# A change to a kernel

A Trainium2 kernel in raw Bass. Each change is traced through the code before it is run; then its result is given, and at the end why.

## The inputs

The reference program's inputs, by name, type and shape:

~~~text
x: float32 [32, 128, 1024]
ctx_4096: float32 [32, 128, 1024]
L0_attn_attn_qkvw: float32 [1024, 3072]
L0_attn_attn_qkvb: float32 [3072]
L0_attn_attn_ow: float32 [1024, 1024]
L0_attn_attn_ob: float32 [1024]
L0_ffn_weight: float32 [1024, 1024]
L0_ffn_bias: float32 [1024]
~~~

## The kernel

This version passes the check below. Parts that the changes do not touch are left out, as marked.

~~~python
from contextlib import ExitStack
import concourse.bass as bass
from concourse import mybir
F32 = mybir.dt.float32
F16 = mybir.dt.float16
I32 = mybir.dt.int32
ALU = mybir.AluOpType
ACT = mybir.ActivationFunctionType
AX = mybir.AxisListType
ABSMAX = bass.bass_isa.ReduceOp.absmax
P = 128
NBATCH, S, H = 32, 128, 1024
HEADS = 32
HD = H // HEADS
KT = H // P
GB = 2
NG = NBATCH // GB
GT = GB * S
QUADS = HEADS // 4
CW = 256
NC_QKV = 3 * H // CW
V_CHUNK = 2 * H // CW
HI, LO = 0, 1
PRODUCTS = ((HI, HI), (LO, HI), (HI, LO))
LN_EPS = 1e-5
XN_SCALE = 64.0
TOP = 2.0 ** 14
TINY = 2.0 ** -60
RSQRT_SEED = float(0x5F3759DF)
EXPONENT_BITS = 0x7F800000
ATT_SCALE = float(HD) ** -0.5
OUTLIER = 6.0
STACK = 3 * HD
STACK_INC = 4 * 16
ROUND = 1.5 * 2.0 ** 23
SLOTS = 4 + QUADS
SCORES_LAG, RECIP_LAG, PV_LAG, CTX_LAG = 3, 4, 5, 6
def wait(eng, sem, value):
    if isinstance(value, int) and value <= 0:
        return
    eng.wait_ge(sem, value)
def settle(eng, shared):
    eng.sem_inc(shared["settled"], 1)
class Steps:
    def __init__(self, eng, sem, base=0):
        self.eng, self.sem, self.base, self.n = eng, sem, base, 0
    def __call__(self, ins):
        ins.then_inc(self.sem, 1)
        self.n += 1
        self.eng.wait_ge(self.sem, self.base + self.n)
def rsqrt_newton(v, step, var, eps_var, y, tmp, after):
    step(v.tensor_scalar(eps_var, var, LN_EPS, None, ALU.add))
    step(v.tensor_scalar(y.bitcast(I32), eps_var.bitcast(I32), -0.5, RSQRT_SEED, ALU.mult, ALU.add))
    for n in range(3):
        step(v.tensor_tensor(tmp, y, y, ALU.mult))
        step(v.scalar_tensor_tensor(out=tmp, in0=tmp, scalar=-0.5, in1=eps_var, op0=ALU.mult, op1=ALU.mult))
        ins = v.scalar_tensor_tensor(out=y, in0=tmp, scalar=1.5, in1=y, op0=ALU.add, op1=ALU.mult)
        step(ins) if n < 2 else after(ins)
RSQRT_STEPS = 11
def phase1(nc, sb, pb, sem, dram, shared):
    x_d, w_d, b_d, ctx_d = dram["x"], dram["qkvw"], dram["qkvb"], dram["attn_ctx"]
    bounce, wo_d = dram["qk_bounce"], dram["ow"]
    fw_d, fq_d, fs_d = dram["fw"], dram["ffn_q"], dram["ffn_scb"]
    ident = shared["ident"]
    omax = shared["wo_max"]
    w = sb("qkv_w", [P, 2, KT, 3 * H], F16)
    stage = sb("w_stage", [P, 2, KT, CW], F32)
    xg = sb("x_group", [P, GB, H], F32)
    xT = [sb(f"xnT{i}", [P, 2, KT, GT], F16) for i in range(2)]
    vv = [sb(f"v{i}", [P, GB, H], F32) for i in range(2)]
    qk32 = sb("qk32", [P, 2, GT], F32)
    qks = sb("qk_parts", [P, 2, 2, GT], F16)
    qst = sb("q_stack", [P, 4, 4, GT], F16)
    kst = sb("k_stack", [P, 4, 4, GT], F16)
    probs = sb("probs", [P, 2, GB, 4, S], F32)
    pT = sb("probsT", [P, GB, 4, S], F32)
    cT = sb("ctxT", [P, GB, 2, KT, S], F16)
    vbias = sb("v_bias", [P, H], F32)
    bcol = sb("qkv_bias_cols", [P, 3 * KT], F32)
    bscaled = sb("qk_bias_scaled", [P, 2 * KT], F32)
    bmax = sb("bias_max", [P, 2, NC_QKV], F32)
    wmax = sb("w_max", [P, 2, NC_QKV], F32)
    wsc = sb("w_scales", [P, 8, NC_QKV], F32)
    escale = sb("exp_scale", [P, 2, 4], F32)
    vsc = sb("ctx_scale", [P, 4], F32)
    stats = sb("ln1_stats", [P, GB, 2, 6], F32)
    mv = sb("ln1_mean_var", [P, GB, 2], F32)
    nwt = sb("ln1_newton", [P, 4, GB], F32)
    mx = sb("score_max", [P, 2, GB, 4], F32)
    negm = sb("neg_max", [P, 2, GB, 4], F32)
    sums = sb("prob_sums", [P, 2, GB, 4], F32)
    rsum = sb("prob_recips", [P, 2, GB, 4], F32)
    acc = [pb(f"acc{i}", [P, 512], F32) for i in range(2)]
    sc_ps = [pb(f"scores{i}", [P, 4, S], F32) for i in range(2)]
    pT_ps = [pb(f"probsT_ps{i}", [P, 4, S], F32) for i in range(2)]
    pv_ps = pb("pv_ps", [P, GB, S], F32)
    xT_ps = pb("xT_ps", [P, GT], F32)
    w_in = [sem("w_in0"), sem("w_in1")]
    bias_in = sem("bias_in")
    x_in = sem("x_in")
    w_absmax = sem("w_absmax")
    w_allmax = sem("w_allmax")
    b_absmax = sem("b_absmax")
    b_allmax = sem("b_allmax")
    w_scaled = sem("w_scaled")
    w_hi = sem("w_hi")
    w_lo = sem("w_lo")
    scale_steps = sem("scale_steps")
    ln_stats = sem("ln1_stats_done")
    ln_steps = sem("ln1_steps")
    ln_coef = sem("ln1_coef")
    xn_ready = sem("xn_ready")
    xT_tr = sem("xT_transposed")
    xT_hi = sem("xT_hi")
    xT_lo = sem("xT_lo")
    v_ready = sem("v_acc_ready")
    qk_ready = sem("qk_acc_ready")
    v_evac = sem("v_evac")
    qk_evac = sem("qk_evac")
    qk_split = sem("qk_split")
    bounce_out = [sem("q_bounce_out"), sem("k_bounce_out")]
    stack_in = [sem(f"stack_in{i}") for i in range(4)]
    scores_ready = sem("scores_ready")
    max_done = sem("max_done")
    negm_ready = sem("negm_ready")
    exp_done = sem("exp_done")
    recip_done = sem("recip_done")
    norm_done = sem("norm_done")
    pT_ready = sem("pT_ready")
    pT_evac = sem("pT_evac")
    pv_ready = sem("pv_ready")
    ctx_hi = sem("ctx_hi")
    ctx_lo = sem("ctx_lo")
    ctx_out = sem("ctx_out")
    wo_cols_in = [sem("wo_cols_in0"), sem("wo_cols_in1")]
    wo_absmax = sem("wo_absmax")
    wo_allmax = sem("wo_allmax")
    wo_steps = sem("wo_steps")
    fw_in = [sem("ffn_w_in0"), sem("ffn_w_in1")]
    fw_steps = sem("ffn_w_steps")
    fw_rounded = sem("ffn_w_plus_round")
    fq_ready = sem("ffn_q_ready")
    fq_out = [sem("ffn_q_out0"), sem("ffn_q_out1")]
    scb_ready = sem("ffn_scb_ready")
    scb = sb("scb", [P, 3, KT], F32)
    wo_scaled = shared["wo_scaled"]
    order = [8, 9, 0, 4, 1, 5, 10, 11, 2, 6, 3, 7]
    assert sorted(order) == list(range(NC_QKV)) and V_CHUNK == 8
    at = {c: n for n, c in enumerate(order)}
    early = 2
    late = {0: (2, 3), **{s: (s + 3,) for s in range(1, NC_QKV - 3)}}
    fw = [xg[:, i, :] for i in range(2)]
    fq = [xT[0][:, i, 0:4, :].rearrange("p a b -> p (a b)") for i in range(2)]
    wo_load = {4: 0, 6: 1, 10: 2, 11: 3}
    def quad_at(g, s, lag, first, tail=False):
        at_slot = s - lag
        if at_slot < 0:
            if first:
                return None
            g, at_slot = g - 1, at_slot + SLOTS
        elif tail:
            return None
        return (g, 2 * (at_slot // 3) + at_slot % 3 - 1) if at_slot % 3 else None
    def acc_of(s, n):
        return acc[(5 * (s // 3) + (0, 1, 3)[s % 3] + n) % 2]
    def sp_chunk(sp, n):
        c = order[n]
        if n >= 2:
            sp.wait_ge(w_lo, n - 1)
            sp.wait_ge(w_hi, n - 1)
        sp.dma_start(stage[:, n % 2, :, :], w_d[:, c * CW:(c + 1) * CW].rearrange("(k p) n -> p k n", p=P)
                     ).then_inc(w_in[n % 2], 16)
    def sp_x(sp, g):
        sp.dma_start(xg[:, :, :], x_d[bass.ds(g * GB, GB)].rearrange("b s h -> s b h")).then_inc(x_in, 16)
    def sp_slot(sp, g, par, s, first, last):
# ... lines 176 to 201 left out
        if last and s in wo_load:
            n = wo_load[s]
            if n == 0:
                sp.wait_ge(w_lo, NC_QKV)
                sp.wait_ge(w_hi, NC_QKV)
            if n >= 2:
                sp.wait_ge(wo_absmax, n - 1)
            sp.dma_start(stage[:, n % 2, :, :], wo_d[:, n * CW:(n + 1) * CW].rearrange("(k p) n -> p k n", p=P)
                         ).then_inc(wo_cols_in[n % 2], 16)
        if quad_at(g, s, 1, first):
# ... lines 212 to 214 left out
    def sp_bounce(sp, quad, n):
# ... lines 216 to 220 left out
        settle(sp, shared)
        for part in (HI, LO):
            sp.dma_start(room[part].rearrange("d h t -> h d t"), qks[:, n, part, :]).then_inc(bounce_out[n], 16)
        sp.wait_ge(bounce_out[n], 32 * (8 * g + j + 1))
        settle(sp, shared)
        pair = HD * (1 - n)
        single = 2 * HD * n
        sp.dma_start(stack[pair:pair + 2 * HD, j % 4, :, :], room.rearrange("r d h t -> (r d) h t")
                     ).then_inc(stack_in[j % 4], 16)
        sp.dma_start(stack[single:single + HD, j % 4, :, :], room[HI]).then_inc(stack_in[j % 4], 16)
    def sp_ctx(sp, g):
        sp.wait_ge(ctx_lo, 8 * (g + 1))
        settle(sp, shared)
        sp.wait_ge(ctx_hi, 8 * (g + 1))
        settle(sp, shared)
        for b in range(GB):
            sp.dma_start(ctx_d[bass.ds(g * GB + b, 1)].rearrange("a p c k s -> p (a c) k s"),
                         cT[:, b, :, :, :]).then_inc(ctx_out, 16)
    def sync(sp):
        sp_x(sp, 0)
        sp_chunk(sp, 0)
        with nc.allow_non_contiguous_dma(reason="3072 biases, once"):
            sp.dma_start(bcol[:, :], b_d.rearrange("(j p) -> p j", p=P)).then_inc(bias_in, 16)
        sp.dma_start(vbias[:, :], b_d[2 * H:3 * H].rearrange("(a n) -> a n", a=1).to_broadcast([P, H])
                     ).then_inc(bias_in, 16)
        for n in range(1, early):
            sp_chunk(sp, n)
        def group(g, par, first=False, last=False):
            for s in range(SLOTS):
                sp_slot(sp, g, par, s, first, last)
        group(0, 0, first=True)
        with sp.Fori(0, NG // 2 - 1) as i:
            group(2 * i + 1, 1)
            group(2 * i + 2, 0)
        group(NG - 1, 1, last=True)
        sp_bounce(sp, (NG - 1, QUADS - 1), 1)
        sp.wait_ge(qk_ready, 16 * NG)
        shared["load_wo"](sp)
        sp_ctx(sp, NG - 1)
        sp.wait_ge(fq_out[0], 16 * (KT // 2 + 1))
        sp.wait_ge(fq_out[1], 16 * (KT // 2))
        sp.wait_ge(ctx_out, 32 * NG)
        settle(sp, shared)
    def gpsimd(po):
        po.wait_ge(b_absmax, 1)
        nc.gpsimd.partition_all_reduce(bmax[:, 1, :], bmax[:, 0, :], P, ABSMAX).then_inc(b_allmax, 1)
        def chunk(n):
            c = order[n]
            po.wait_ge(w_absmax, n + 1)
            nc.gpsimd.partition_all_reduce(wmax[:, 1, c:c + 1], wmax[:, 0, c:c + 1], P, ABSMAX
                                           ).then_inc(w_allmax, 1)
        def slot(g, s, first=False, tail=False):
            if first:
                for n in late.get(s, ()):
                    chunk(n)
            if quad_at(g, s, RECIP_LAG, first, tail):
                gq, j = quad_at(g, s, RECIP_LAG, first, tail)
                po.wait_ge(recip_done, 8 * gq + j + 1)
                for b in range(GB):
                    nc.gpsimd.tensor_tensor(
                        probs[:, j % 2, b, :, :], probs[:, j % 2, b, :, :],
                        rsum[:, j % 2, b, :].rearrange("p (h a) -> p h a", a=1).to_broadcast([P, 4, S]),
                        ALU.mult).then_inc(norm_done, 1)
            if tail and s == 0:
                po.wait_ge(wo_absmax, 4)
                nc.gpsimd.partition_all_reduce(omax[:, 4:8], omax[:, 0:4], P, ABSMAX).then_inc(wo_allmax, 1)
        for n in range(early):
            chunk(n)
        for s in range(SLOTS):
            slot(0, s, first=True)
        with po.Fori(1, NG) as g:
            for s in range(SLOTS):
                slot(g, s)
        for s in range(RECIP_LAG):
            slot(NG, s, tail=True)
    def scalar(ac):
        def chunk(n):
            c = order[n]
            ac.wait_ge(w_scaled, n + 1)
            nc.scalar.activation(w[:, HI, :, c * CW:(c + 1) * CW], stage[:, n % 2, :, :], ACT.Copy,
                                 scale=wsc[:, 0, c:c + 1]).then_inc(w_hi, 1)
        def normalise(g):
            ac.wait_ge(ln_coef, g + 1)
            for b in range(GB):
                nc.scalar.activation(xg[:, b, :], xg[:, b, :], ACT.Identity, scale=nwt[:, 2, b:b + 1],
                                     bias=nwt[:, 3, b:b + 1]).then_inc(xn_ready, 1)
        def xt_hi(g, par, kt):
            ac.wait_ge(xT_tr, 8 * g + kt + 1)
            nc.scalar.activation(xT[par][:, HI, kt, :], xT_ps[:, :], ACT.Copy).then_inc(xT_hi, 1)
        def evac(quad, n):
            gq, j = quad
            bank = acc_of(3 * (j // 2) + 1 + j % 2, n)
            ac.wait_ge(qk_ready, 16 * gq + 2 * j + n + 1)
            wait(ac, qk_split, 32 * gq + 4 * (j - 1) + 2 * n + 2)
            jj = n * KT + j
            c = jj // 2
            nc.scalar.activation(qk32[:, n, :], bank[:, 0:GT], ACT.Identity,
                                 scale=wsc[:, 5, c:c + 1], bias=bscaled[:, jj:jj + 1]).then_inc(qk_evac, 1)
        def exps(quad, b):
            gq, j = quad
            unit = 16 * gq + 2 * j + b
            ac.wait_ge(negm_ready, unit + 1)
            wait(ac, pT_ready, unit - 4 + 1)
            for h in range(4):
                ins = nc.scalar.activation(
                    probs[:, j % 2, b, h, :], sc_ps[b][:, h, :], ACT.Exp,
                    bias=negm[:, j % 2, b, h:h + 1], scale=escale[:, 0, j // 2:j // 2 + 1],
                    accum_out=sums[:, j % 2, b, h:h + 1])
            ins.then_inc(exp_done, 1)
        def slot(g, par, s, first, last, tail=False):
            def quad(lag):
                return quad_at(g, s, lag, first, tail)
            if quad(1):
                evac(quad(1), 1)
            if quad(CTX_LAG):
                gq, j = quad(CTX_LAG)
                ac.wait_ge(pv_ready, 8 * gq + j + 1)
                if j == 0:
                    wait(ac, ctx_out, 32 * gq)
                nc.scalar.activation(cT[:, :, HI, j, :], pv_ps[:, :, :], ACT.Copy, scale=vsc[:, 2:3]
                                     ).then_inc(ctx_hi, 1)
            if s == 3 and not last:
                normalise(g + 1)
            if last and not tail and 0 <= s - 2 < KT:
                n = s - 2
                ac.wait_ge(fw_rounded, n + 1)
                if n >= 2:
                    ac.wait_ge(fq_out[n % 2], 16 * (n // 2))
                nc.scalar.activation(fq[n % 2], fw[n % 2], ACT.Copy, bias=-ROUND).then_inc(fq_ready, 1)
            if quad(0):
                evac(quad(0), 0)
            if quad(SCORES_LAG):
                exps(quad(SCORES_LAG), 0)
            if s >= 4 and not last:
                xt_hi(g + 1, 1 - par, s - 4)
            if quad(SCORES_LAG):
                exps(quad(SCORES_LAG), 1)
            if first:
                for n in late.get(s, ()):
                    chunk(n)
        normalise(0)
        for kt in range(KT):
            xt_hi(0, 0, kt)
        for n in range(early):
            chunk(n)
        for s in range(SLOTS):
            slot(0, 0, s, True, False)
        with ac.Fori(0, NG // 2 - 1) as i:
            for s in range(SLOTS):
                slot(2 * i + 1, 1, s, False, False)
            for s in range(SLOTS):
                slot(2 * i + 2, 0, s, False, False)
        for s in range(SLOTS):
            slot(NG - 1, 1, s, False, True)
        for s in range(CTX_LAG):
            slot(NG, 0, s, False, True, tail=True)
    def vector(ve):
        v = nc.vector
        step = Steps(ve, scale_steps)
        def pow2(out, in_):
            step(v.tensor_scalar(out, in_, TINY, None, ALU.max))
            step(v.tensor_scalar(out.bitcast(I32), out.bitcast(I32), EXPONENT_BITS, None, ALU.bitwise_and))
        def chunk_max(n):
            c = order[n]
            ve.wait_ge(w_in[n % 2], 16 * (n // 2 + 1))
            v.tensor_reduce(wmax[:, 0, c:c + 1], stage[:, n % 2, :, :], AX.XY, ALU.max, apply_absolute_value=True).then_inc(w_absmax, 1)
        def chunk(n):
            c = order[n]
            def col(i):
                return wsc[:, i, c:c + 1]
            ve.wait_ge(w_allmax, n + 1)
            pow2(col(1), wmax[:, 1, c:c + 1])
            step(v.reciprocal(col(0), col(1)))
            v.tensor_scalar(col(0), col(0), TOP, None, ALU.mult).then_inc(w_scaled, 1)
            step(v.tensor_scalar(col(2), col(1), 1.0 / (TOP * XN_SCALE), None, ALU.mult))
            if n == 0:
                ve.wait_ge(b_allmax, 1)
            step(v.tensor_scalar(col(3), wmax[:, 1, c:c + 1], float(H), bmax[:, 1, c:c + 1], ALU.mult, ALU.add))
            pow2(col(3), col(3))
            if c < V_CHUNK:
                step(v.reciprocal(col(4), col(3)))
                step(v.tensor_scalar(col(4), col(4), TOP, None, ALU.mult))
                step(v.tensor_scalar(col(5), col(2), col(4), None, ALU.mult))
                step(v.tensor_scalar(bscaled[:, 2 * c:2 * c + 2], bcol[:, 2 * c:2 * c + 2], col(4), None, ALU.mult))
            if 4 <= c < V_CHUNK:
                i = c - 4
                for sign in range(2):
                    factor = ATT_SCALE / TOP ** 2 * (1 - 2 * sign)
                    step(v.tensor_scalar(escale[:, sign, i:i + 1], wsc[:, 3, i:i + 1], col(3), factor,
                                         ALU.mult, ALU.mult))
            if n == at[NC_QKV - 1]:
                step(v.tensor_reduce(vsc[:, 0:1], wsc[:, 3, V_CHUNK:], AX.X, ALU.max))
                step(v.reciprocal(vsc[:, 1:2], vsc[:, 0:1]))
                step(v.tensor_scalar(vsc[:, 2:3], vsc[:, 1:2], TOP, None, ALU.mult))
                step(v.tensor_scalar(shared["ctx_unscale"][:, 0:1], vsc[:, 0:1], 1.0 / TOP, None, ALU.mult))
            ve.wait_ge(w_hi, n + 1)
            v.scalar_tensor_tensor(out=w[:, LO, :, c * CW:(c + 1) * CW], in0=stage[:, n % 2, :, :],
                                   scalar=col(0), in1=w[:, HI, :, c * CW:(c + 1) * CW],
                                   op0=ALU.mult, op1=ALU.subtract).then_inc(w_lo, 1)
        def wo_scales():
            st = Steps(ve, wo_steps)
            ve.wait_ge(wo_allmax, 1)
            st(v.tensor_reduce(omax[:, 8:9], omax[:, 4:8], AX.X, ALU.max))
            st(v.tensor_scalar(omax[:, 9:10], omax[:, 8:9], TINY, None, ALU.max))
            st(v.tensor_scalar(omax[:, 9:10].bitcast(I32), omax[:, 9:10].bitcast(I32), EXPONENT_BITS, None,
                               ALU.bitwise_and))
            st(v.reciprocal(omax[:, 10:11], omax[:, 9:10]))
            st(v.tensor_scalar(omax[:, 12:13], omax[:, 9:10], shared["ctx_unscale"][:, 0:1], 1.0 / TOP,
                               ALU.mult, ALU.mult))
            v.tensor_scalar(omax[:, 11:12], omax[:, 10:11], TOP, None, ALU.mult).then_inc(wo_scaled, 1)
        def ln_batch(g, b):
            ve.wait_ge(x_in, 16 * (g + 1))
            settle(ve, shared)
            for i in range(2):
                v.bn_stats(stats[:, b, i, :], xg[:, b, 512 * i:512 * (i + 1)]).then_inc(ln_stats, 1)
        ln_ops = GB + RSQRT_STEPS + 1
        def ln_coefs(g):
            ve.wait_ge(ln_stats, 4 * (g + 1))
            st = Steps(ve, ln_steps, ln_ops * g)
            for b in range(GB):
                settle(ve, shared)
                st(v.bn_aggr(mv[:, b, :], stats[:, b, :, :].rearrange("p a c -> p (a c)")))
            rsqrt_newton(v, st, mv[:, :, 1], nwt[:, 0, :], nwt[:, 1, :], nwt[:, 2, :], st)
            st(v.tensor_scalar(nwt[:, 2, :], nwt[:, 1, :], XN_SCALE, None, ALU.mult))
            v.scalar_tensor_tensor(out=nwt[:, 3, :], in0=mv[:, :, 0], scalar=-1.0, in1=nwt[:, 2, :],
                                   op0=ALU.mult, op1=ALU.mult).then_inc(ln_coef, 1)
            assert st.n == ln_ops, st.n
        def xt_lo(g, par, kt):
            ve.wait_ge(xT_hi, 8 * g + kt + 1)
            v.tensor_tensor(xT[par][:, LO, kt, :], xT_ps[:, :], xT[par][:, HI, kt, :], ALU.subtract
                            ).then_inc(xT_lo, 1)
        def split(quad, n):
            gq, j = quad
            ve.wait_ge(qk_evac, 16 * gq + 2 * j + n + 1)
            wait(ve, bounce_out[n], 32 * (8 * gq + j))
            v.tensor_copy(qks[:, n, HI, :], qk32[:, n, :]).then_inc(qk_split, 1)
            ve.wait_ge(qk_split, 32 * gq + 4 * j + 2 * n + 1)
            v.tensor_tensor(qks[:, n, LO, :], qk32[:, n, :], qks[:, n, HI, :], ALU.subtract
                            ).then_inc(qk_split, 1)
        def slot(g, par, s, first, last, tail=False):
            def quad(lag):
                return quad_at(g, s, lag, first, tail)
            if first and s in late:
                chunk_max(late[s][0])
# ... lines 465 to 470 left out
            if quad(CTX_LAG):
                gq, j = quad(CTX_LAG)
                ve.wait_ge(ctx_hi, 8 * gq + j + 1)
                v.scalar_tensor_tensor(out=cT[:, :, LO, j, :], in0=pv_ps[:, :, :], scalar=vsc[:, 2:3],
                                       in1=cT[:, :, HI, j, :], op0=ALU.mult, op1=ALU.subtract
                                       ).then_inc(ctx_lo, 1)
            if quad(1):
                split(quad(1), 1)
            if quad(RECIP_LAG):
                gq, j = quad(RECIP_LAG)
                ve.wait_ge(exp_done, 16 * gq + 2 * j + 2)
                v.reciprocal(rsum[:, j % 2, :, :], sums[:, j % 2, :, :]).then_inc(recip_done, 1)
            if s == 3 and not last:
                ln_coefs(g + 1)
            if quad(SCORES_LAG):
                gq, j = quad(SCORES_LAG)
                for b in range(GB):
                    unit = 16 * gq + 2 * j + b
                    ve.wait_ge(scores_ready, unit + 1)
                    v.tensor_reduce(mx[:, j % 2, b, :], sc_ps[b][:, :, :], AX.X, ALU.max).then_inc(max_done, 1)
                    ve.wait_ge(max_done, unit + 1)
                    v.tensor_scalar(negm[:, j % 2, b, :], mx[:, j % 2, b, :],
                                    escale[:, 1, j // 2:j // 2 + 1], None, ALU.mult).then_inc(negm_ready, 1)
            if quad(0):
                split(quad(0), 0)
# ... lines 496 to 500 left out
            if last and not tail and 0 <= s - 1 < KT:
                n = s - 1
                ve.wait_ge(fw_in[n % 2], 16 * (n // 2 + 1))
                st = Steps(ve, fw_steps, 5 * n)
                st(v.tensor_reduce(scb[:, 0, n:n + 1], fw[n % 2], AX.X, ALU.max, apply_absolute_value=True))
                st(v.tensor_scalar(scb[:, 1, n:n + 1], scb[:, 0, n:n + 1], 1e-8, None, ALU.max))
                st(v.reciprocal(scb[:, 1, n:n + 1], scb[:, 1, n:n + 1]))
                st(v.tensor_scalar(scb[:, 1, n:n + 1], scb[:, 1, n:n + 1], 127.0, None, ALU.mult))
                st(v.tensor_scalar(fw[n % 2], fw[n % 2], scb[:, 1, n:n + 1], ROUND, ALU.mult, ALU.add))
                v.tensor_scalar(fw[n % 2], fw[n % 2], ROUND + 127.0, ROUND - 127.0, ALU.min, ALU.max
                                ).then_inc(fw_rounded, 1)
                if n == KT - 1:
                    v.tensor_scalar(scb[:, 2, :], scb[:, 0, :], 1.0 / 127.0, None, ALU.mult).then_inc(scb_ready, 1)
            if (last and not tail and s >= 9) or (tail and s == 0):
                n = 3 if tail else s - 9
                ve.wait_ge(wo_cols_in[n % 2], 16 * (n // 2 + 1))
                v.tensor_reduce(omax[:, n:n + 1], stage[:, n % 2, :, :], AX.XY, ALU.max,
                                apply_absolute_value=True).then_inc(wo_absmax, 1)
            if tail and s == 2:
                wo_scales()
            if s % 3 == 0 and not tail:
                b, half = s // 3 % 2, s // 6
                ve.wait_ge(v_ready, 4 * g + s // 3 + 1)
                for i in range(2):
                    c = V_CHUNK + 2 * half + i
                    cols = slice(half * 512 + i * CW, half * 512 + (i + 1) * CW)
                    ins = v.scalar_tensor_tensor(out=vv[par][:, b, cols], in0=acc_of(s, 0)[:, i * CW:(i + 1) * CW],
                                                 scalar=wsc[:, 2, c:c + 1], in1=vbias[:, cols],
                                                 op0=ALU.mult, op1=ALU.add)
                ins.then_inc(v_evac, 1)
            if first:
# ... lines 532 to 535 left out
        ve.wait_ge(bias_in, 32)
        v.tensor_reduce(bmax[:, 0, :], bcol[:, :].rearrange("p (c j) -> p c j", j=2), AX.X, ALU.max, apply_absolute_value=True
                        ).then_inc(b_absmax, 1)
        for b in range(GB):
# ... lines 540 to 558 left out
    def tensor(pe):
        t = nc.tensor
        def transpose_x(g, kt):
            pe.wait_ge(xn_ready, GB * (g + 1))
            wait(pe, xT_lo, 8 * g + kt)
            for b in range(GB):
                ins = t.transpose(xT_ps[:, b * S:(b + 1) * S], xg[:, b, kt * P:(kt + 1) * P], ident[:, :])
            ins.then_inc(xT_tr, 1)
        def v_half_unit(g, par, s, n, first):
            b, half = s // 3 % 2, s // 6
            if n == 0:
                wait(pe, qk_evac, 16 * g + 4 * (s // 3) - 1)
                if first:
                    pe.wait_ge(w_lo, at[V_CHUNK + 2 * half + 1] + 1)
            for kt in range(4 * n, 4 * n + 4):
                for xp, wp in PRODUCTS:
# ... lines 575 to 579 left out
        def qk_unit(g, par, s, n, first):
# ... lines 581 to 585 left out
            if first:
                pe.wait_ge(w_lo, at[n * 4 + j // 2] + 1)
            col = n * H + j * P
            for kt in range(KT):
                for xp, wp in PRODUCTS:
                    ins = t.matmul(acc_of(s, n)[:, 0:GT], w[:, wp, kt, col:col + P], xT[par][:, xp, kt, :],
                                   start=(kt == 0 and xp == wp), stop=(kt == KT - 1 and wp == LO))
            ins.then_inc(qk_ready, 1)
        def unit(g, par, s, n, first):
            if s % 3 == 0:
                v_half_unit(g, par, s, n, first)
            else:
                qk_unit(g, par, s, n, first)
        def slot(g, par, s, first, last, tail=False):
            def quad(lag):
                return quad_at(g, s, lag, first, tail)
            if quad(PV_LAG):
                gq, j = quad(PV_LAG)
                for b in range(GB):
                    pe.wait_ge(norm_done, 16 * gq + 2 * j + b + 1)
                    wait(pe, pT_evac, 16 * gq + 2 * j + b - 1)
                    for h in range(4):
                        ins = t.transpose(pT_ps[b][:, h, :], probs[:, j % 2, b, h, :], ident[:, :])
                    ins.then_inc(pT_ready, 1)
            if not tail:
                if s == 0:
                    pe.wait_ge(xT_lo, 8 * (g + 1))
                    pe.wait_ge(xT_hi, 8 * (g + 1))
                unit(g, par, s, 0, first)
            if quad(SCORES_LAG):
                gq, j = quad(SCORES_LAG)
                pe.wait_ge(stack_in[j % 4], STACK_INC * (2 * gq + j // 4 + 1))
                for b in range(GB):
                    wait(pe, exp_done, 16 * gq + 2 * j + b - 1)
                    tok = slice(b * S, (b + 1) * S)
                    for h in range(4):
                        ins = t.matmul(sc_ps[b][:, h, :], qst[0:STACK, j % 4, h, tok], kst[0:STACK, j % 4, h, tok],
                                       start=True, stop=True)
                    ins.then_inc(scores_ready, 1)
            if quad(PV_LAG):
                gq, j = quad(PV_LAG)
                pq = par if s >= PV_LAG else 1 - par
                wait(pe, ctx_lo, 8 * gq + j)
                pe.wait_ge(v_evac, 4 * gq + 2 + 2 * (j // 4))
                for b in range(GB):
                    pe.wait_ge(pT_evac, 16 * gq + 2 * j + b + 1)
                    for h in range(4):
                        head = 4 * j + h
                        ins = t.matmul(pv_ps[h * HD:(h + 1) * HD, b, :], vv[pq][:, b, head * HD:(head + 1) * HD],
                                       pT[:, b, h, :], start=True, stop=True, skip_group_check=True)
                ins.then_inc(pv_ready, 1)
            if s >= 4 and not last:
                transpose_x(g + 1, s - 4)
            if not tail:
                unit(g, par, s, 1, first)
# ... lines 641 to 652 left out
        for s in range(PV_LAG):
            slot(NG, 0, s, False, True, tail=True)
    return {"sync": sync, "gpsimd": gpsimd, "scalar": scalar, "vector": vector, "tensor": tensor}
def phase2(nc, sb, pb, sem, dram, shared):
    x_d, c4_d, ctx_d, wo_d, ob_d = dram["x"], dram["ctx"], dram["attn_ctx"], dram["ow"], dram["ob"]
# ... lines 658 to 713 left out
    def bounds(n, i, par):
        if not isinstance(n, int):
            return True, True, True
        return n < NBATCH, 1 <= n <= NBATCH, n >= 2
    def rounds(eng, body):
        for n in (0, 1):
            body(n, n // 2, n % 2)
        with eng.Fori(1, NBATCH // 2) as i:
            body(2 * i, i, 0)
            body(2 * i + 1, i, 1)
        for n in (NBATCH, NBATCH + 1):
            body(n, n // 2, n % 2)
    def prev(i, par):
        return i if par else i - 1
    def load_wo(sp):
        for kt in range(0, KT, 2):
            sp.dma_start(stage[:, kt:kt + 2, :], wo_d[kt * P:(kt + 2) * P, :].rearrange("(k p) n -> p k n", p=P)
                         ).then_inc(wo_in, 16)
    shared["load_wo"] = load_wo
    def sync(sp):
        entered(sp)
        sp.dma_start(obias[:, :], ob_d.rearrange("(a n) -> a n", a=1).to_broadcast([P, H])).then_inc(ob_in, 16)
        def load_cin(n, i, par):
            wait(sp, a_ready, 2 * n - 2)
            settle(sp, shared)
            sp.dma_start(cin[par][:, :, :, :], ctx_d[bass.ds(n, 1)].rearrange("a p c k s -> p (a c) k s")
                         ).then_inc(cin_in[par], 16)
        def body(n, i, par):
            is0, is1, is2 = bounds(n, i, par)
            if not is0:
                return
            if not (isinstance(n, int) and n == 0):
                load_cin(n, i, par)
            wait(sp, x1_done, 2 * n - 2)
            settle(sp, shared)
            sp.dma_start(xin[par][:, :], x_d[bass.ds(n, 1)].rearrange("a s h -> s (a h)")).then_inc(x_in[par], 16)
            wait(sp, d_ready, n - 1)
            settle(sp, shared)
            sp.dma_start(c4[par][:, :], c4_d[bass.ds(n, 1)].rearrange("a s h -> s (a h)")).then_inc(c4_in[par], 16)
        load_cin(0, 0, 0)
        rounds(sp, body)
    def gpsimd(po):
        entered(po)
        po.wait_ge(ob_in, 16)
        def body(n, i, par):
            if not bounds(n, i, par)[0]:
                return
            po.wait_ge(x_in[par], 16 * i + 16)
            nc.gpsimd.tensor_tensor(xin[par][:, :], xin[par][:, :], obias[:, :], ALU.add).then_inc(xb_ready, 1)
        rounds(po, body)
    def scalar(ac):
        entered(ac)
        ac.wait_ge(wo_scaled, 1)
        ac.wait_ge(wo_in, 16 * (KT // 2))
        for kt in range(KT):
            nc.scalar.activation(wo[:, HI, kt, :], stage[:, kt, :], ACT.Copy, scale=omax[:, 11:12]).then_inc(wo_hi, 1)
        def evac(n, par, use, dst):
            ac.wait_ge(t_ready[0], 2 * n - 1 + use)
            wait(ac, c_ready, n - 1)
            nc.scalar.activation(dst[:, 0:4, :], t_ps[0][:, :, :], ACT.Copy).then_inc(t_evac[0], 1)
        def body(n, i, par):
            is0, is1, is2 = bounds(n, i, par)
            if is2:
                ac.wait_ge(negm_ready, n - 1)
                nc.scalar.activation(probs[par][:, :], c_ps[:, :], ACT.Exp, bias=sm[:, 1:2], scale=float(P) ** -0.5,
                                     accum_out=sm[:, 2:3]).then_inc(exp_done, 1)
            if is1:
# ... lines 781 to 795 left out
    def vector(ve):
# ... lines 797 to 800 left out
        for kt in range(KT):
            ve.wait_ge(wo_hi, kt + 1)
            v.scalar_tensor_tensor(out=wo[:, LO, kt, :], in0=stage[:, kt, :], scalar=omax[:, 11:12],
                                   in1=wo[:, HI, kt, :], op0=ALU.mult, op1=ALU.subtract).then_inc(wo_lo, 1)
        def x1_half(m, par, half):
            cols = slice(half * 512, half * 512 + 512)
            ve.wait_ge(a_ready, 2 * m + half + 1)
            if half == 0:
                ve.wait_ge(xb_ready, m + 1)
                ve.wait_ge(wo_lo, KT)
            v.scalar_tensor_tensor(out=x2[:, m, cols], in0=a_ps[half][:, :], scalar=omax[:, 12:13],
                                   in1=xin[par][:, cols], op0=ALU.mult, op1=ALU.add).then_inc(x1_done, 1)
            ve.wait_ge(x1_done, 2 * m + half + 1)
            settle(ve, shared)
            v.bn_stats(st2[:, half, :], x2[:, m, cols]).then_inc(st2_done, 1)
        coef_ops = 1 + RSQRT_STEPS
        def coefs(m, st, stats, nw, done):
            settle(ve, shared)
            st(v.bn_aggr(nw[:, 0:2], stats[:, :, :].rearrange("p a c -> p (a c)")))
            rsqrt_newton(v, st, nw[:, 1:2], nw[:, 2:3], nw[:, 3:4], nw[:, 5:6], st)
            v.scalar_tensor_tensor(out=nw[:, 4:5], in0=nw[:, 0:1], scalar=-1.0, in1=nw[:, 3:4],
                                   op0=ALU.mult, op1=ALU.mult).then_inc(done, 1)
            assert st.n == coef_ops, st.n
        def evac(n, use, dst):
            ve.wait_ge(t_ready[1], 2 * n - 1 + use)
            wait(ve, c_ready, n - 1)
            v.tensor_copy(dst[:, 4:8, :], t_ps[1][:, :, :]).then_inc(t_evac[1], 1)
        def body(n, i, par):
            is0, is1, is2 = bounds(n, i, par)
            if is2:
                ve.wait_ge(c_ready, n - 1)
                v.tensor_reduce(sm[:, 0:1], c_ps[:, :], AX.X, ALU.max).then_inc(max_steps, 1)
                ve.wait_ge(max_steps, n - 1)
                v.tensor_scalar(sm[:, 1:2], sm[:, 0:1], -float(P) ** -0.5, None, ALU.mult).then_inc(negm_ready, 1)
            if is1:
                x1_half(n - 1, 1 - par, 1)
            if is2:
                ve.wait_ge(exp_done, n - 1)
                v.reciprocal(sm[:, 3:4], sm[:, 2:3]).then_inc(recip_done, 1)
                ve.wait_ge(recip_done, n - 1)
                v.tensor_scalar(probs[par][:, :], probs[par][:, :], sm[:, 3:4], None, ALU.mult).then_inc(pn_ready, 1)
            if is1:
                ve.wait_ge(st2_done, 2 * n)
                wait(ve, xn2_ready, n - 1)
                coefs(n - 1, Steps(ve, ln2_steps, coef_ops * (n - 1)), st2, nw2, coef2)
            if is0:
                x1_half(n, par, 0)
            if is2:
                ve.wait_ge(d_ready, n - 1)
                for half in range(2):
                    cols = slice(half * 512, half * 512 + 512)
                    v.tensor_tensor(x2[:, n - 2, cols], d_ps[half][:, :], x2[:, n - 2, cols], ALU.add
                                    ).then_inc(x2_done, 1)
                for half in range(2):
# ... lines 855 to 860 left out
            if is2:
                ve.wait_ge(st3_done, 2 * (n - 1))
                coefs(n - 2, Steps(ve, ln3_steps, (coef_ops + 1) * (n - 2)), st3, nw3, coef3_ready)
                ve.wait_ge(coef3_ready, n - 1)
                v.tensor_copy(coef3[:, n - 2, :], nw3[:, 3:5]).then_inc(ln3_steps, 1)
            if is2:
                ve.wait_ge(sq_ready, n - 1)
                ve.wait_ge(colmax, n - 1)
                v.tensor_tensor(colsq[:, :], colsq[:, :], row[:, :], ALU.max).then_inc(colmax, 1)
        rounds(ve, body)
    def tensor(pe):
        t = nc.tensor
        entered(pe)
        def project(n, par, half, kts):
            for kt in kts:
                if isinstance(n, int) and n == 0 and half == 0:
                    pe.wait_ge(wo_lo, kt + 1)
                for xp, wp in PRODUCTS:
                    ins = t.matmul(a_ps[half][:, :], cin[par][:, xp, kt, :], wo[:, wp, kt, half * 512:half * 512 + 512],
                                   start=(kt == 0 and xp == wp), stop=(kt == KT - 1 and wp == LO))
            return ins
        def transposes(n, src, use):
            for bank in range(2):
                wait(pe, t_evac[bank], 2 * (n - 1) + use)
                for k in range(4):
                    kt = 4 * bank + k
                    ins = t.transpose(t_ps[bank][:, k, :], src[:, kt * P:(kt + 1) * P], ident[:, :])
                ins.then_inc(t_ready[bank], 1)
# ... lines 889 to 919 left out
        rounds(pe, body)
    return {"sync": sync, "gpsimd": gpsimd, "scalar": scalar, "vector": vector, "tensor": tensor}
def phase3(nc, sb, pb, sem, dram, shared):
    fq_d, fs_d, fb_d, out_d = dram["ffn_q"], dram["ffn_scb"], dram["fb"], dram["out"]
# ... lines 924 to 934 left out
    flag = sb("outlier_flag", [P, 2], F32)
    flag_i = sb("outlier_flag_i", [P, 1], I32)
    xn = [sb(f"xn3_{i}", [P, H], F32) for i in range(2)]
    cx = [sb(f"cx{i}", [P, H], F16) for i in range(2)]
# ... lines 939 to 976 left out
    def rounds(eng, body):
        for n in range(6):
            body(n, n // 2, n % 2)
        with eng.Fori(3, NBATCH // 2) as i:
            body(2 * i, i, 0)
            body(2 * i + 1, i, 1)
        for n in range(NBATCH, NBATCH + 3):
            body(n, n // 2, n % 2)
    def exists(n):
        return not isinstance(n, int) or 0 <= n < NBATCH
    def pairs(eng, body):
        with eng.Fori(0, NBATCH // 2) as i:
            body(2 * i, i, 0)
            body(2 * i + 1, i, 1)
    def outliers_only(eng, body):
        eng.wait_ge(flag_ready, 1)
        found = eng.value_load(flag_i[0:1, 0:1])
        with eng.If(found > 0):
            with eng.Fori(0, NBATCH) as n:
                body(n)
    def sync(sp):
# ... lines 998 to 1005 left out
        def body(n, i, par):
            sp.wait_ge(out_ready, n + 1)
            settle(sp, shared)
            sp.dma_start(out_d[bass.ds(n, 1)].rearrange("a s h -> s (a h)"), ob[par][:, :]
                         ).then_inc(out_done[par], 16)
# ... lines 1011 to 1013 left out
        def fix(n):
            sp.dma_start(ob[0][:, :], out_d[bass.ds(n, 1)].rearrange("a s h -> s (a h)")).then_inc(o_in, 16)
            sp.wait_ge(f_steps, 6 * n + 6)
            settle(sp, shared)
            sp.dma_start(out_d[bass.ds(n, 1)].rearrange("a s h -> s (a h)"), ob[0][:, :]).then_inc(o_back, 16)
            sp.wait_ge(o_back, 16 * n + 16)
            settle(sp, shared)
        outliers_only(sp, fix)
    def gpsimd(po):
        po.wait_ge(done2, n2)
        po.wait_ge(fb_in, 16)
        po.wait_ge(bc_evac, 2)
        def body(r, i, par):
            if exists(r - 2):
                wait(po, out_ready, r - 3)
                nc.gpsimd.tensor_tensor(xb[par][:, :], x2[:, r - 2, :], fbias[:, :], ALU.add).then_inc(xb_ready, 1)
            if exists(r):
                po.wait_ge(xn3_ready, r + 1)
                nc.gpsimd.tensor_tensor(xn[par][:, :], xn[par][:, :], inrow[:, :], ALU.mult).then_inc(masked, 1)
        rounds(po, body)
    def scalar(ac):
        ac.wait_ge(done2, n2)
# ... lines 1036 to 1059 left out
        def fix(n):
            settle(ac, shared)
            nc.scalar.activation(xn[0][:, :], x2[:, n, :], ACT.Identity, scale=coef3[:, n, 0:1],
                                 bias=coef3[:, n, 1:2]).then_inc(f_xn, 1)
            for part in range(2):
                ac.wait_ge(f_tr, 2 * n + part + 1)
                nc.scalar.activation(cxT[part][:, :, :], t_ps[part][:, :, :], ACT.Copy).then_inc(f_ev, 1)
            ac.wait_ge(f_steps, 6 * n + 6)
        outliers_only(ac, fix)
    def vector(ve):
        v = nc.vector
        ve.wait_ge(done2, n2)
        step = Steps(ve, in_steps)
        for half in range(2):
            ve.wait_ge(col_tr, half + 1)
            step(v.tensor_reduce(incol[:, 0, 4 * half:4 * half + 4], b_ps[half][:, :, :], AX.X, ALU.max))
        step(v.tensor_scalar(incol[:, 1, :], incol[:, 0, :], OUTLIER ** 2, None, ALU.is_le))
        for k in range(KT):
            if k >= 4:
                ve.wait_ge(bc_ready, k - 3)
            v.tensor_scalar(diag[:, k % 4, :], ident[:, :], incol[:, 1, k:k + 1], None, ALU.mult
                            ).then_inc(diag_ready, 1)
        for half in range(2):
# ... lines 1083 to 1085 left out
        ve.wait_ge(bc_evac, 2)
        step(v.tensor_reduce(flag[:, 0:1], inrow[:, :], AX.X, ALU.min))
        step(v.tensor_scalar(flag[:, 1:2], flag[:, 0:1], -1.0, 1.0, ALU.mult, ALU.add))
        v.tensor_copy(flag_i[:, :], flag[:, 1:2]).then_inc(flag_ready, 1)
        ve.wait_ge(scb_in, 16)
        def row_scale(n, par):
            ve.wait_ge(masked, n + 1)
            st = Steps(ve, rm_steps, 3 * n)
            st(v.tensor_reduce(rm[:, par, 0:1], xn[par][:, :], AX.X, ALU.max, apply_absolute_value=True))
            st(v.tensor_scalar(rm[:, par, 1:2], rm[:, par, 0:1], 1e-8, None, ALU.max))
            st(v.reciprocal(rm[:, par, 2:3], rm[:, par, 1:2]))
            v.tensor_scalar(rm[:, par, 2:3], rm[:, par, 2:3], 127.0, None, ALU.mult).then_inc(rs_ready, 1)
        def result(n, blk, par):
            ve.wait_ge(m_ready, n + 1)
            ve.wait_ge(rm_done, n + 1)
            wait(ve, out_done[par], 16 * blk)
            for half in range(2):
                cols = slice(half * 512, half * 512 + 512)
                v.scalar_tensor_tensor(out=ob[par][:, cols], in0=m_ps[par][half][:, :], scalar=rm[:, par, 3:4],
                                       in1=scbrow[:, cols], op0=ALU.mult, op1=ALU.mult).then_inc(m_evac, 1)
            ve.wait_ge(m_evac, 2 * n + 2)
            ve.wait_ge(xb_ready, n + 1)
            v.tensor_tensor(ob[par][:, :], ob[par][:, :], xb[par][:, :], ALU.add).then_inc(out_ready, 1)
        def body(r, i, par):
            if exists(r - 1):
                row_scale(r - 1, 1 - par)
            if exists(r - 3):
                result(r - 3, i - 1 if par else i - 2, 1 - par)
            if exists(r - 1):
                v.tensor_scalar(rm[:, 1 - par, 3:4], rm[:, 1 - par, 1:2], 1.0 / 127.0, None, ALU.mult
                                ).then_inc(rm_done, 1)
        rounds(ve, body)
# ... lines 1118 to 1137 left out
        def transpose_cb(ot):
            pe.wait_ge(cb_in[ot % 4], 16 * (ot // 4 + 1))
            if ot >= 2:
                pe.wait_ge(cbT_evac, ot - 1)
            for kt in range(KT):
                ins = t.transpose(t_ps[ot % 2][:, kt, :], cb[:, ot % 4, kt * P:(kt + 1) * P], ident16[:, :])
            ins.then_inc(cbT_tr, 1)
# ... lines 1145 to 1191 left out
def decoder_layer(nc, dram):
    with ExitStack() as whole:
        def maker(ctx):
            return (lambda name, shape, dt: ctx.enter_context(nc.sbuf_tensor(name, shape, dt)),
                    lambda name, shape, dt: ctx.enter_context(nc.psum_tensor(name, shape, dt)),
                    lambda name: whole.enter_context(nc.semaphore(name)))
        sb, _, sem = maker(whole)
        consts_ready = sem("consts_ready")
        phase1_done = sem("phase1_done")
        shared = {
            "ident": sb("ident", [P, P], F32),
            "ctx_unscale": sb("ctx_unscale", [P, 1], F32),
            "wo_max": sb("wo_max", [P, 13], F32),
            "wo_scaled": sem("wo_scaled"),
            "coef3": sb("ln3_coefs", [P, NBATCH, 2], F32),
# ... lines 1207 to 1223 left out
        def _(sp):
            one["sync"](sp)
            sp.sem_inc(phase1_done, 1)
            two["sync"](sp)
            three["sync"](sp)
        @block.gpsimd
        def _(po):
            for n, ident in enumerate((shared["ident"], shared["ident16"])):
                nc.gpsimd.memset(ident[:, :], 0.0).then_inc(consts_ready, 1)
                po.wait_ge(consts_ready, 2 * n + 1)
                nc.gpsimd.affine_select(out=ident[:, :], in_=ident[:, :], compare_op=ALU.not_equal, fill=1.0, base=0,
                                        pattern=[[-1, P]], channel_multiplier=1).then_inc(consts_ready, 1)
            nc.gpsimd.memset(shared["ones"][:, :], 1.0).then_inc(consts_ready, 1)
            nc.gpsimd.memset(shared["magic"][:, :], ROUND).then_inc(consts_ready, 1)
            one["gpsimd"](po)
            two["gpsimd"](po)
            three["gpsimd"](po)
        @block.scalar
        def _(ac):
            one["scalar"](ac)
            two["scalar"](ac)
            three["scalar"](ac)
        @block.vector
        def _(ve):
            one["vector"](ve)
            two["vector"](ve)
            three["vector"](ve)
        @block.tensor
        def _(pe):
            one["tensor"](pe)
            two["tensor"](pe)
            three["tensor"](pe)
_INS = {"x": "x", "ctx": "ctx_4096", "qkvw": "L0_attn_attn_qkvw", "qkvb": "L0_attn_attn_qkvb",
        "ow": "L0_attn_attn_ow", "ob": "L0_attn_attn_ob", "fw": "L0_ffn_weight", "fb": "L0_ffn_bias"}
def build(nc):
    shapes = {"x": (NBATCH, S, H), "ctx": (NBATCH, S, H), "qkvw": (H, 3 * H), "qkvb": (3 * H,),
              "ow": (H, H), "ob": (H,), "fw": (H, H), "fb": (H,)}
    dram = {k: nc.dram_tensor(f"in_{k}", s, F32, kind="ExternalInput").ap() for k, s in shapes.items()}
    dram["out"] = nc.dram_tensor("out", (NBATCH, S, H), F32, kind="ExternalOutput").ap()
    dram["attn_ctx"] = nc.dram_tensor("attn_ctx", (NBATCH, P, 2, KT, S), F16, kind="Internal").ap()
    dram["ffn_q"] = nc.dram_tensor("ffn_q", (KT, P, H), F16, kind="Internal").ap()
    dram["ffn_scb"] = nc.dram_tensor("ffn_scb", (H,), F32, kind="Internal").ap()
    dram["qk_bounce"] = nc.dram_tensor("qk_bounce", (4, 2, 2, HD, 4, GT), F16, kind="Internal").ap()
    decoder_layer(nc, dram)
def kernel(**inputs):
    import numpy as np
    import concourse.bacc as bacc
    from concourse.bass_utils import run_bass_kernel_spmd
    nc = bacc.Bacc("TRN2", target_bir_lowering=False, num_devices=1)
    build(nc)
    arrays = {f"in_{k}": np.ascontiguousarray(inputs[name]) for k, name in _INS.items()}
    return run_bass_kernel_spmd(nc, [arrays], core_ids=[0]).results[0]["out"]
~~~

## The check

Each version is built for the chip and then run in the instruction-level simulator with its race detector on. The run must end, and the outputs must be finite and agree with the reference within bounds. A version can fail by a data race, a semaphore race, a deadlock, NaN or inf, wrong values, a read of memory that it has not written, or a refusal by the build. The simulator fills memory that was never written with NaN and refuses most reads of bytes that still belong to an earlier tile.

## Change 1, to the kernel above

~~~diff
--- before.py
+++ after.py
@@ -28,6 +28,8 @@
 TINY = 2.0 ** -60
 RSQRT_SEED = float(0x5F3759DF)
 EXPONENT_BITS = 0x7F800000
+ROUND_BITS = 1.5 * 2.0 ** 46
+TOP_OVER = float((2 * 127 + 14) << 23)
 ATT_SCALE = float(HD) ** -0.5
 OUTLIER = 6.0
 STACK = 3 * HD
@@ -106,6 +108,7 @@
     w_hi = sem("w_hi")
     w_lo = sem("w_lo")
     scale_steps = sem("scale_steps")
+    scales_done = sem("scales_done")
     ln_stats = sem("ln1_stats_done")
     ln_steps = sem("ln1_steps")
     ln_coef = sem("ln1_coef")
@@ -264,11 +267,45 @@
     def gpsimd(po):
         po.wait_ge(b_absmax, 1)
         nc.gpsimd.partition_all_reduce(bmax[:, 1, :], bmax[:, 0, :], P, ABSMAX).then_inc(b_allmax, 1)
+        g = nc.gpsimd
+        step = Steps(po, scale_steps)
+        def pow2(out, in_):
+            step(g.tensor_scalar(out, in_, TINY, None, ALU.max))
+            step(g.tensor_scalar(out, out.bitcast(I32), ROUND_BITS, None, ALU.add))
+            step(g.tensor_scalar(out.bitcast(I32), out, -ROUND_BITS, None, ALU.add))
         def chunk(n):
             c = order[n]
+            def col(i):
+                return wsc[:, i, c:c + 1]
             po.wait_ge(w_absmax, n + 1)
-            nc.gpsimd.partition_all_reduce(wmax[:, 1, c:c + 1], wmax[:, 0, c:c + 1], P, ABSMAX
-                                           ).then_inc(w_allmax, 1)
+            g.partition_all_reduce(wmax[:, 1, c:c + 1], wmax[:, 0, c:c + 1], P, ABSMAX).then_inc(w_allmax, 1)
+            po.wait_ge(w_allmax, n + 1)
+            pow2(col(1), wmax[:, 1, c:c + 1])
+            g.tensor_scalar(col(0).bitcast(I32), col(1).bitcast(I32), -1.0, TOP_OVER, ALU.mult, ALU.add
+                            ).then_inc(w_scaled, 1)
+            step(g.tensor_scalar(col(2), col(1), 1.0 / (TOP * XN_SCALE), None, ALU.mult))
+            if n == 0:
+                po.wait_ge(b_allmax, 1)
+            step(g.tensor_scalar(col(3), wmax[:, 1, c:c + 1], float(H), bmax[:, 1, c:c + 1], ALU.mult, ALU.add))
+            pow2(col(3), col(3))
+            if c < V_CHUNK:
+                step(g.tensor_scalar(col(4).bitcast(I32), col(3).bitcast(I32), -1.0, TOP_OVER, ALU.mult, ALU.add))
+                step(g.tensor_scalar(col(5), col(2), col(4), None, ALU.mult))
+                step(g.tensor_scalar(bscaled[:, 2 * c:2 * c + 2], bcol[:, 2 * c:2 * c + 2], col(4), None, ALU.mult))
+            if 4 <= c < V_CHUNK:
+                i = c - 4
+                for sign in range(2):
+                    factor = ATT_SCALE / TOP ** 2 * (1 - 2 * sign)
+                    step(g.tensor_scalar(escale[:, sign, i:i + 1], wsc[:, 3, i:i + 1], col(3), factor,
+                                         ALU.mult, ALU.mult))
+            if n == at[NC_QKV - 1]:
+                bound = [wsc[:, 3, m:m + 1] for m in range(V_CHUNK, NC_QKV)]
+                step(g.tensor_scalar(vsc[:, 0:1], bound[0], bound[1], bound[2], ALU.max, ALU.max))
+                step(g.tensor_scalar(vsc[:, 0:1], vsc[:, 0:1], bound[3], None, ALU.max))
+                step(g.tensor_scalar(vsc[:, 2:3].bitcast(I32), vsc[:, 0:1].bitcast(I32), -1.0, TOP_OVER,
+                                     ALU.mult, ALU.add))
+                step(g.tensor_scalar(shared["ctx_unscale"][:, 0:1], vsc[:, 0:1], 1.0 / TOP, None, ALU.mult))
+            po.sem_inc(scales_done, 1)
         def slot(g, s, first=False, tail=False):
             if first:
                 for n in late.get(s, ()):
@@ -376,46 +413,16 @@
             slot(NG, 0, s, False, True, tail=True)
     def vector(ve):
         v = nc.vector
-        step = Steps(ve, scale_steps)
-        def pow2(out, in_):
-            step(v.tensor_scalar(out, in_, TINY, None, ALU.max))
-            step(v.tensor_scalar(out.bitcast(I32), out.bitcast(I32), EXPONENT_BITS, None, ALU.bitwise_and))
         def chunk_max(n):
             c = order[n]
             ve.wait_ge(w_in[n % 2], 16 * (n // 2 + 1))
             v.tensor_reduce(wmax[:, 0, c:c + 1], stage[:, n % 2, :, :], AX.XY, ALU.max, apply_absolute_value=True).then_inc(w_absmax, 1)
         def chunk(n):
             c = order[n]
-            def col(i):
-                return wsc[:, i, c:c + 1]
-            ve.wait_ge(w_allmax, n + 1)
-            pow2(col(1), wmax[:, 1, c:c + 1])
-            step(v.reciprocal(col(0), col(1)))
-            v.tensor_scalar(col(0), col(0), TOP, None, ALU.mult).then_inc(w_scaled, 1)
-            step(v.tensor_scalar(col(2), col(1), 1.0 / (TOP * XN_SCALE), None, ALU.mult))
-            if n == 0:
-                ve.wait_ge(b_allmax, 1)
-            step(v.tensor_scalar(col(3), wmax[:, 1, c:c + 1], float(H), bmax[:, 1, c:c + 1], ALU.mult, ALU.add))
-            pow2(col(3), col(3))
-            if c < V_CHUNK:
-                step(v.reciprocal(col(4), col(3)))
-                step(v.tensor_scalar(col(4), col(4), TOP, None, ALU.mult))
-                step(v.tensor_scalar(col(5), col(2), col(4), None, ALU.mult))
-                step(v.tensor_scalar(bscaled[:, 2 * c:2 * c + 2], bcol[:, 2 * c:2 * c + 2], col(4), None, ALU.mult))
-            if 4 <= c < V_CHUNK:
-                i = c - 4
-                for sign in range(2):
-                    factor = ATT_SCALE / TOP ** 2 * (1 - 2 * sign)
-                    step(v.tensor_scalar(escale[:, sign, i:i + 1], wsc[:, 3, i:i + 1], col(3), factor,
-                                         ALU.mult, ALU.mult))
-            if n == at[NC_QKV - 1]:
-                step(v.tensor_reduce(vsc[:, 0:1], wsc[:, 3, V_CHUNK:], AX.X, ALU.max))
-                step(v.reciprocal(vsc[:, 1:2], vsc[:, 0:1]))
-                step(v.tensor_scalar(vsc[:, 2:3], vsc[:, 1:2], TOP, None, ALU.mult))
-                step(v.tensor_scalar(shared["ctx_unscale"][:, 0:1], vsc[:, 0:1], 1.0 / TOP, None, ALU.mult))
+            ve.wait_ge(scales_done, n + 1)
             ve.wait_ge(w_hi, n + 1)
             v.scalar_tensor_tensor(out=w[:, LO, :, c * CW:(c + 1) * CW], in0=stage[:, n % 2, :, :],
-                                   scalar=col(0), in1=w[:, HI, :, c * CW:(c + 1) * CW],
+                                   scalar=wsc[:, 0, c:c + 1], in1=w[:, HI, :, c * CW:(c + 1) * CW],
                                    op0=ALU.mult, op1=ALU.subtract).then_inc(w_lo, 1)
         def wo_scales():
             st = Steps(ve, wo_steps)
~~~

### Trace

1. The diff, in order.
 - Constants `ROUND_BITS` = 1.5·2^46 and `TOP_OVER` = 268·2^23 are added.
 - Semaphore `scales_done` is added.
 - In `gpsimd`: a name `g`, a `Steps(po, scale_steps)`, a new `pow2`, and a `chunk(n)` that now writes `wsc` columns 0, 2, 3, 4, 5 (and 1), `bscaled`, `escale`, `vsc[:, 0]`, `vsc[:, 2]` and `ctx_unscale`. It increments `w_scaled`, `scale_steps` and `scales_done`.
 - In `vector`: the same arithmetic, its `Steps` and the wait on `w_allmax` go. A wait on `scales_done` comes in, and the scalar is spelled `wsc[:, 0, c:c + 1]`.

2. Arithmetic of `pow2`. After `max` with TINY, the bits are read as int32 and 1.5·2^46 is added, written as fp32. The sum lies in [2^46, 2^47), where the fp32 spacing is 2^23. The write therefore rounds the bit pattern to a whole exponent step. The third instruction subtracts the constant and writes int32. For 1.25 (0x3FA00000) the result is 127·2^23, which is 1.0. For 1.75 it is 128·2^23, which is 2.0. So this rounds to nearest where the old mask took the floor. The split into two instructions keeps the rounding at the fp32 write even if the ALU were wider inside.

3. Does round-to-nearest break a bound? The value over its power of two was in [1, 2) and is now in [0.75, 1.5). Times TOP = 16384 this is at most 24576, inside fp16. The |q| bound `wmax*H + bmax` is scaled the same way, to at most 24576. The smaller side loses one bit of headroom, which the HI/LO split absorbs. All unscale factors (`col(2)`, `col(5)`, `escale`, `ctx_unscale`) come from the same rounded columns. Consistent.

4. Reciprocal by integers: `-1.0 * bits + TOP_OVER`. For 2^k the bits are (127+k)·2^23, and the result is (141−k)·2^23, which is 2^(14−k) = TOP/2^k. That equals the old reciprocal times TOP. At k = −60 it is 201·2^23, below 2^31, so int32 holds it. Each term is a small integer times 2^23, so it is exact in fp32. `TOP_OVER` itself exceeds 2^31, but it is an fp32 immediate, as the Trainium skill's page on DVE scalar operands describes immediates for that engine. `rsqrt_newton` has the same int-in, fp32-immediate, int-out form. The values hold.

5. Operand legality on GpSimd. All operands are SBUF tensors: `wmax`, `bmax`, `wsc`, `bcol`, `bscaled`, `escale`, `vsc`, `ctx_unscale`. None is PSUM, which the skill's PSUM page forbids there. The ops are max, add and mult, with no bitwise op or reciprocal left. The two pointer scalars `bound[1]` and `bound[2]` are both fp32. The Trainium skill does not list `tensor_scalar` with pointer scalars for GpSimd either way. Nothing printed makes it illegal, so a small doubt stays.

6. Does `g` get clobbered? `with po.Fori(1, NG) as g` rebinds the local that `chunk` and `pow2` close over. Calls of `chunk`: n = 0, 1 before slots, then in `slot(0, s, first=True)`: s=0 gives 2, 3, and s=1..8 give 4..11. All twelve run before the Fori. Inside `slot`, the parameter `g` hides only slot's own view; `chunk` still sees `nc.gpsimd`. The tail uses `nc.gpsimd` by name. Harmless.

7. Same-engine order on Pool. The GPSIMD page says consecutive Pool instructions are no barrier across cores and a reader of another core's partitions needs a wait. `partition_all_reduce` is followed by `po.wait_ge(w_allmax, n + 1)` before `pow2` reads `wmax[:, 1]`. `b_allmax` is awaited at n = 0 before the first read of `bmax[:, 1]`. Each `step` waits for its own completion, with one cumulative count. In `chunk` the only instruction without a wait of its own is the `col(0)` write with `w_scaled`; its input `col(1)` is already settled, and no later Pool instruction reads or writes `col(0)`.

8. Who wrote `bcol` before Pool reads it? SP's DMA. Vector does `ve.wait_ge(bias_in, 32)` and then the reduce that increments `b_absmax`; Pool waits `b_absmax` first. Both bias DMAs add up to 32, so the full count is met. Ordered.

9. `po.sem_inc(scales_done, 1)` is a sequencer instruction, and the skill's PSUM page warns that such an increment does not signal completion of engine work before it. What can be in flight? For c ≥ 8 the last op is the last step of `pow2(col(3), col(3))`; for c < 4 the `bscaled` step; for c in 4..7 the second `escale` step; for n = 7 (c = 11) the `ctx_unscale` step. Each is waited for. Only the `col(0)` write has no wait of its own. Vector also waits `w_hi >= n + 1`, which ACT raises after `ac.wait_ge(w_scaled, n + 1)`, and that increment is attached to the write itself. So Vector's read of `wsc[:, 0, c]` is covered by the second wait.

10. Removed ordering: DVE used to own these columns. Later readers:
 - `wsc[:, 2, c]` in the v evacuation: `v_ready` follows PE's `w_lo` wait, and Vector passed `scales_done` before issuing that `w_lo`.
 - `wsc[:, 5, c]` and `bscaled` in ACT `evac`: c = 4n + j//2 matches PE's `at[n * 4 + j // 2] + 1`, then `qk_ready`.
 - `escale[i]`: chunk c = 4+i, whose `w_lo` precedes k of quad j = 2i; scores and `negm_ready` follow from it.
 - `vsc[:, 2]`: written at n = 7. First ACT use is slot 7. PE's slot 6 runs `unit(..., 6, 0)`, waiting `w_lo >= at[11] + 1 = 8`, before the PV matmuls that raise `pv_ready`.
 - `ctx_unscale`: read in `wo_scales`, after the last group. Every chain passes through `w_lo`, hence `scales_done`.

11. Inputs across chunks on Pool: `escale` for c=4 needs `wsc[:, 3, 0]`, and order puts 0 at n=2, 4 at n=3; likewise 1/5, 2/6, 3/7. `bound` needs c = 8, 9, 10, 11 at n = 0, 1, 6, 7. All are written by n = 7. `vsc[:, 1]` is no longer written and has no printed reader.

12. Deadlock? Pool chunk n waits only `w_absmax` n+1 and its own counts, as before. Vector waits `scales_done` where it waited `w_allmax`. ACT's `w_scaled` now comes earlier. ACT then reads `stage[n % 2]`, already landed because Pool followed `w_absmax`, which followed `w_in`. SP refills that slot only after both `w_lo` and `w_hi`. `w_hi` columns have no earlier reader. No cycle appears.

13. Semaphores: `scale_steps`, `scales_done` and `w_scaled` each have Pool as sole incrementer and monotonic waits. The left-out lines of `vector` might mention the removed local `step`; nothing printed shows that, and it is left open.

14. Forecast. The riskiest new access is Vector's read of `wsc[:, 0, c:c + 1]` after a sequencer-only increment; `ve.wait_ge(w_hi, n + 1)` closes it through ACT's wait on `w_scaled`. The remaining doubt is the builder's acceptance of the Pool forms. A pass is expected.

Verdict before the run: it passes the check (chance of passing: 85 in 100).

### Result

The version passed the check.

## Why change 1 passed

A near version was refused by the build:

~~~text
AssertionError: tensor_tensor on nc.gpsimd: max with in0 dt.float32, in1 dt.float32 and out dt.float32 has no Pool-engine datapath: with a floating-point out the Pool engine runs only pow, or add, subtract and mult on floating-point inputs (neuron-cc: NCC_IBIR766 "the Pool engine only supports pow/add/subtract/mult for float TensorTensor", or NCC_IXCG966 / NCC_IXCG083 when in0 is a 32- or 64-bit integer); use nc.vector.tensor_tensor
  line 1245, in _: one["gpsimd"](po)
  line 327, in gpsimd: slot(0, s, first=True)
  line 312, in slot: chunk(n)
  line 302, in chunk: step(g.tensor_tensor(vsc[:, 0:2], wsc[:, 3, V_CHUNK:V_CHUNK + 2], wsc[:, 3, V_CHUNK + 2:NC_QKV],
~~~

From that version to this one:

~~~diff
--- before.py
+++ after.py
@@ -300,7 +300,7 @@
                                          ALU.mult, ALU.mult))
             if n == at[NC_QKV - 1]:
-                step(g.tensor_tensor(vsc[:, 0:2], wsc[:, 3, V_CHUNK:V_CHUNK + 2], wsc[:, 3, V_CHUNK + 2:NC_QKV],
-                                     ALU.max))
-                step(g.tensor_tensor(vsc[:, 0:1], vsc[:, 0:1], vsc[:, 1:2], ALU.max))
+                bound = [wsc[:, 3, m:m + 1] for m in range(V_CHUNK, NC_QKV)]
+                step(g.tensor_scalar(vsc[:, 0:1], bound[0], bound[1], bound[2], ALU.max, ALU.max))
+                step(g.tensor_scalar(vsc[:, 0:1], vsc[:, 0:1], bound[3], None, ALU.max))
                 step(g.tensor_scalar(vsc[:, 2:3].bitcast(I32), vsc[:, 0:1].bitcast(I32), -1.0, TOP_OVER,
                                      ALU.mult, ALU.add))
~~~

The deciding rule comes from the message: with a floating-point out, `tensor_tensor` on `nc.gpsimd` runs only pow, or add, subtract and mult on floating-point inputs. The near version folded the four bounds with two `g.tensor_tensor(..., ALU.max)` calls on fp32. The traceback names the first, at `vsc[:, 0:2]`, reached through `chunk` from `slot(0, s, first=True)`. This version takes the same maximum with `tensor_scalar`: `bound[0]` is the input, `bound[1]` and `bound[2]` are pointer scalars under `ALU.max, ALU.max`, and a second call adds `bound[3]`. The refusal concerns `tensor_tensor`, and the build accepted this form. The remaining Pool arithmetic also avoids a bitwise op and a reciprocal, through the `ROUND_BITS` rounding and `TOP_OVER` minus the bits.

Ordering needs a look at `po.sem_inc(scales_done, 1)`, since the write of `col(0)` has no wait of its own before it. The skill's PSUM page says a sequencer-only increment is no completion signal. That write carries `.then_inc(w_scaled, 1)`. ScalarE waits on it before raising `w_hi`, and VectorE waits `w_hi` at `n + 1` before reading `wsc[:, 0, c:c + 1]`. Every other scale write is awaited through `step` before the increment. The chip's behaviour is not run.

The trace in hindsight. The forecast was right. Step 9 traced the ordering and closed the `col(0)` write through `w_scaled` and `w_hi`. Steps 2 to 4 closed the values; the ratio range of 0.75 to 1.5, the 24576 bound and the exponent 14−k recount correctly. The bound of 24576 already includes it. Step 12's "now comes earlier" is an unmeasured guess, and nothing rests on it. Step 5 left open whether Pool takes `tensor_scalar` with two pointer scalars and max; the pass settles that for this build. It did not identify that the same maximum as `tensor_tensor` is refused. Step 13's doubt about left-out uses of `step` in `vector` is settled too, since the version was built and ran.

To carry over. When scale arithmetic moves from VectorE to GpSimd, check each pair of instruction form and op against the engine's rules, since fp32 max was refused as `tensor_tensor` and accepted as `tensor_scalar`. For a trailing `sem_inc`, list each earlier write not yet awaited and find the completion-attached increment its reader reaches.
